# A change to a kernel

A Trainium2 kernel in raw Bass. Each change is traced through the code before it is run; then its result is given, and at the end why.

## The inputs

The reference program's inputs, by name, type and shape:

~~~text
x: float32 [6250, 256]
src: int32 [106250]
dst: int32 [106250]
edge_attr_16: float32 [106250, 16]
edge_attr_4: float32 [106250, 4]
edge_attr_64: float32 [106250, 64]
L0_gnn_W_up0: float32 [64, 64]
L0_gnn_W_up1: float32 [64, 64]
L0_gnn_M1: float32 [16, 64]
L0_gnn_M2: float32 [64, 64]
L0_gnn_M3: float32 [64, 64]
L0_gnn_M4: float32 [64, 256]
L0_gnn_W_lin0: float32 [64, 64]
L0_gnn_W_lin1: float32 [64, 64]
L0_gnn_Wsc0: float32 [64, 64]
L0_gnn_Wsc1: float32 [64, 64]
L0_gnn_Wc0: float32 [64, 5]
L0_gnn_Wc1: float32 [64, 4]
L0_gnn_WB0: float32 [64, 64]
L0_gnn_WB1: float32 [64, 64]
L0_gnn_gamma0: float32 [64]
L0_gnn_beta0: float32 [64]
L0_gnn_gamma1: float32 [64]
L1_gnn_W_src: float32 [256, 256]
L1_gnn_gamma: float32 [256]
L1_gnn_beta: float32 [256]
L2_gnn_W: float32 [256, 256]
L2_gnn_W_e: float32 [64, 256]
L2_gnn_att_src: float32 [8, 32]
L2_gnn_att_dst: float32 [8, 32]
L2_gnn_att_edge: float32 [8, 32]
L2_gnn_bias: float32 [256]
L2_gnn_gamma: float32 [256]
L2_gnn_beta: float32 [256]
L3_gnn_W: float32 [256, 256]
L3_gnn_att_src: float32 [8, 32]
L3_gnn_att_dst: float32 [8, 32]
L3_gnn_bias: float32 [256]
L3_gnn_gamma: float32 [256]
L3_gnn_beta: float32 [256]
~~~

## The kernel

This version passes the check below. Parts that the changes do not touch are left out, as marked.

~~~python
from contextlib import ExitStack
import numpy as np
import concourse.bass as bass
from concourse import mybir
F32 = mybir.dt.float32
BF16 = mybir.dt.bfloat16
I32 = mybir.dt.int32
ALU = mybir.AluOpType
ACT = mybir.ActivationFunctionType
AX = mybir.AxisListType
DVE = mybir.EngineType.DVE
PE = mybir.EngineType.PE
ds = bass.ds
P = 128
N, E, D = 6250, 106250, 256
NT = 49
LN = N - (NT - 1) * P
NP = NT * P
ET = 831
FT = ET - 1
LE = E - FT * P
ST = ET + NT
Z = 7
SP_ = Z * P
C = 64
H, CH = 8, 32
HW = CH + 1
TW = H * HW
G = 7
NG = NT // G
# ... lines 31 to 33 left out
EPS = 1e-5
U = 16
NB = ST // U
U2 = 10
# ... lines 38 to 43 stand in the diff
class Count:
    def __init__(self, sem):
        self.sem, self.base, self.n = sem, 0, 0
    def inc(self, ins, by=1):
        ins.then_inc(self.sem, by)
        self.n += by
        return ins
    def value(self):
        return self.base + self.n
    def set(self, base):
        self.base, self.n = base, 0
def scope(nc, sems, gathers=()):
    es = ExitStack()
# ... lines 57 to 106 left out
def reach(eng, sem, value):
    if not isinstance(value, int) or value > 0:
        eng.wait_ge(sem, value)
class Net:
    pass
def tiles(ap):
# ... lines 113 to 130 stand in the diff
        thr = sb("thr", [P, NT])
        onei = sb("onei", [P, NT], I32)
        ones1 = sb("ones1", [P, NT])
        svi = sb("svi", [P, Z], I32)
# ... lines 135 to 143 left out
        tf = sb("tf", [P, Z])
        ti = k.tile_of
# ... lines 146 to 148 left out
        srcf = sb("srcf", [P, Z, P])
        rel = sb("rel", [P, Z, P])
# ... lines 151 to 158 left out
        meta = sb("meta", [P, 4, Z])
        metaT = sb("metaT", [4 * Z, P])
        meta2 = sb("meta2", [P, 2, Z])
        metaT2 = sb("metaT2", [2 * Z, P])
        row = sb("row", [1, SP_])
        nextp = sb("nextp", [P, Z])
        by = sb("by", [NB, 5, U])
        lastp = sb("lastp", [NB, 1])
        big2 = sb("big2", [NB, NT])
# ... lines 168 to 202 stand in the diff
            sp.dma_start(k.meta[0:4].rearrange("a (m q) -> (a m) q", q=P), metaT[:, :]).then_inc(S["ms"], 16)
            sp.wait_ge(S["ms"], 16)
            sp.dma_start(row[:, :], k.meta[0:1]).then_inc(S["ml"], 16)
            sp.dma_start(nextp[:, 0:Z - 1], k.meta[1, 1:1 + (Z - 1) * P].rearrange("(m q) -> q m", q=P),
                         allow_slow_non_contiguous=True).then_inc(S["nx"], 16)
            sp.dma_start(nextp[0:P - 1, Z - 1:Z], k.meta[1, (Z - 1) * P + 1:SP_].rearrange("(m q) -> q m", q=P - 1),
                         allow_slow_non_contiguous=True).then_inc(S["nx"], 16)
            for a in range(3):
                sp.dma_start(by[:, a, :], k.meta[1 + a, 0:ST].rearrange("(b u) -> b u", u=U)).then_inc(S["hd"], 16)
            sp.dma_start(lastp[1:NB, :], k.meta[2, 0:ST].rearrange("(b u) -> b u", u=U)[0:NB - 1, U - 1:U],
                         allow_slow_non_contiguous=True).then_inc(S["hd"], 16)
            sp.wait_ge(S["sl"], 6)
            sp.dma_start(k.lines.rearrange("(m q) f -> q m f", q=P), lines[:, :, :]).then_inc(S["st"], 16)
            sp.wait_ge(S["me"], 2)
            sp.dma_start(k.meta[4:6].rearrange("a (m q) -> (a m) q", q=P), metaT2[:, :]).then_inc(S["ms"], 16)
            sp.wait_ge(S["ms"], 32)
            for a in (3, 4):
# ... lines 220 to 229 stand in the diff
            g.memset(k.ones[:, :], 1.0).then_inc(S["fill"], 1)
            c = Count(S["pool"])
            c.inc(g.iota(thri[:, :], pattern=[[P, NT]], base=0, channel_multiplier=0))
# ... lines 233 to 238 left out
            c.inc(g.memset(nextp[:, :], 0.0))
            c.inc(g.memset(lastp[:, :], -1.0))
            g.wait_ge(c.sem, 9)
# ... lines 242 to 294 stand in the diff
            def step(ins):
                c.inc(ins)
# ... lines 297 to 309 stand in the diff
            nc.vector.tensor_reduce(cnt[:, :], cmp[:, :, :], AX.X, ALU.add).then_inc(S["cnt"], 1)
            v.wait_ge(S["c"], 1)
            step(nc.vector.tensor_tensor(pos[:, :], ps[0][:, 0:NT], ones1[:, :], ALU.add))
            step(nc.vector.tensor_tensor(big[:, :, :], each(sv[:, :], 2, [P, Z, NT]), each(pos[:, :], 1, [P, Z, NT]),
                                         ALU.is_gt))
            step(nc.vector.tensor_reduce(xs[:, :], big[:, :, :], AX.X, ALU.add))
            step(nc.vector.tensor_tensor(big[:, :, :], each(sv[:, :], 2, [P, Z, NT]), each(pos[:, :], 1, [P, Z, NT]),
                                         ALU.is_equal))
# ... lines 318 to 324 stand in the diff
                                         each(thr[:, 1:NT], 1, [P, Z, NT - 1]), ALU.is_ge))
            step(nc.vector.tensor_reduce(jm[:, :], big[:, :, 1:NT], AX.X, ALU.add))
            step(nc.vector.scalar_tensor_tensor(out=use[:, :], in0=xs[:, :], scalar=float(P), in1=dstf[:, :, 1],
# ... lines 328 to 338 left out
            nc.vector.tensor_copy(relb[:, :, :], rel[:, :, :]).then_inc(S["sc"], 1)
            v.wait_ge(S["gr"], 16 * Z)
            nc.vector.tensor_copy(srcf[:, :, :], srci[:, :, :]).then_inc(S["gs"], 1)
# ... lines 342 to 344 left out
            c.inc(nc.vector.tensor_copy(meta[:, 0, :], jm[:, :]))
            c.inc(nc.vector.tensor_scalar(meta[:, 1, :], npen[:, :, 0], -1.0, None, ALU.mult))
            c.inc(nc.vector.tensor_copy(meta[:, 2, :], dstf[:, :, P]))
# ... lines 348 to 360 stand in the diff
            step(nc.vector.tensor_scalar(npen[:, :, P], nextp[:, :], -1.0, None, ALU.mult))
            for m in range(Z):
                c.inc(nc.vector.tensor_tensor_scan(run[:, 0, m, :], none[:, :], npen[:, m, 0:P], 0.0, ALU.add, ALU.max))
                step(nc.vector.tensor_tensor_scan(run[:, 1, m, :][:, ::-1], none[:, :], npen[:, m, 1:P + 1][:, ::-1], 0.0,
                                                  ALU.add, ALU.max))
            nc.vector.tensor_scalar(lines[:, :, 0:P + 1], npen[:, :, :], -1.0, None, ALU.mult).then_inc(S["sl"], 1)
            for a in range(2):
                nc.vector.tensor_scalar(lines[:, :, P + 1 + a * P:P + 1 + (a + 1) * P], run[:, a, :, :], -1.0, None,
                                        ALU.mult).then_inc(S["sl"], 1)
            nc.vector.tensor_scalar(meta2[:, 0, :], run[:, 0, :, P - 1], -1.0, None, ALU.mult).then_inc(S["sl"], 1)
            nc.vector.tensor_scalar(meta2[:, 1, :], run[:, 1, :, 0], -1.0, None, ALU.mult).then_inc(S["sl"], 1)
            nc.vector.tensor_tensor(lines[:, :, 3 * P + 1:LW], dstf[:, :, 1:P + 1], dstf[:, :, 2:P + 2], ALU.not_equal
# ... lines 373 to 380 stand in the diff
            v.wait_ge(S["ct"], 1)
            for a in range(2):
                rows_ = heads[:, a * H * K:(a + 1) * H * K].rearrange("b (h u) -> b h u", u=K)
                nc.vector.tensor_copy(rows_[:, :, 1 - a:K - a], each(by[:, 3 + a, :], 1, [NB, H, U])).then_inc(S["cv"], 1)
# ... lines 385 to 387 left out
                                                op0=ALU.mult, op1=ALU.add))
            nc.vector.tensor_scalar(heads[:, 2 * H * K:2 * H * K + P], k.iota[0:NB, :], lastp[:, 0:1], None,
                                    ALU.is_equal).then_inc(S["cv"], 1)
# ... lines 391 to 402 stand in the diff
        raw = es.enter_context(nc.sbuf_tensor(tag + "raw", [P, NT, 6], F32))
        mv = es.enter_context(nc.sbuf_tensor(tag + "mv", [P, NT, 2], F32))
        std = es.enter_context(nc.sbuf_tensor(tag + "std", [P, NT], F32))
        block = es.enter_context(nc.Block())
        @block.vector
        def _(v):
            for j in range(NT):
                nc.vector.bn_stats(raw[:, j, :], k.x[:, j, :]).then_inc(s[tag + "st"], 1)
# ... lines 411 to 414 left out
            nc.vector.tensor_scalar(k.rstd[:, :], mv[:, :, 1], EPS, None, ALU.add).then_inc(s[tag + "ep"], 1)
# ... lines 416 to 425 left out
def project(nc, k, tag, load_weights, weight_loads, outputs, width, split=False, att=None, self_score=False):
    names = ["w", "h", "tr", "ht", "mm", "o", "sum", "fold", "st0", "st1", "kp", "sc"]
    es, s = scope(nc, [tag + n for n in names])
    with es:
        S = {n: s[tag + n] for n in names}
        def sb(name, shape, dt=F32):
            return es.enter_context(nc.sbuf_tensor(tag + name, shape, dt))
        KP = 2 * H
        ow = TW + KP if att else width
        w = sb("w", [P, 2, width // 2 if split else ow])
        h = sb("hh", [P, 2, D])
        hT = sb("hT", [P, 2, 2, P])
        o = sb("o", [P, 2, ow])
        if att:
            vec = sb("vec", [P, 2, D])
            prod = sb("prod", [P, 2, 2, D])
            kept = sb("kept", [P, NT, KP])
            rest = sb("rest", [P, 2, NT, H])
        psT = es.enter_context(nc.psum_tensor(tag + "psT", [P, 2, 512], F32))
        psO = es.enter_context(nc.psum_tensor(tag + "psO", [P, 2, 512], F32))
        block = es.enter_context(nc.Block())
        stores = [S["st0"], S["st1"]]
# ... lines 448 to 467 left out
        def _(a):
            def work(t, b):
                reach(a, S["tr"], t - 1)
                hv, xv = h[:, b, :], k.x[:, t, :]
                sc, sh = k.rstd[:, t:t + 1], k.shift[:, t:t + 1]
                if split:
                    nc.scalar.activation(hv[:, 0:C], xv[:, 0:C], ACT.Relu, bias=sh, scale=sc)
                    nc.scalar.activation(hv[:, C:D].rearrange("p (x c) -> p x c", x=3),
                                         xv[:, C:D].rearrange("p (c x) -> p x c", x=3), ACT.Relu, bias=sh,
                                         scale=sc).then_inc(S["h"], 1)
                else:
                    nc.scalar.activation(hv, xv, ACT.Relu, bias=sh, scale=sc).then_inc(S["h"], 1)
# ... lines 480 to 501 left out
            def turn(t, b):
                pe.wait_ge(S["h"], t + 1)
                reach(pe, S["ht"], t - 1)
                for q in range(2):
                    ins = nc.tensor.transpose(psT[:, b, q * P:(q + 1) * P], h[:, b, q * P:(q + 1) * P], k.ident[:, :])
                ins.then_inc(S["tr"], 1)
            def multiply(t, b):
                pe.wait_ge(S["ht"], t + 1)
                reach(pe, S["o"], t - 1)
                for q in range(2):
                    if split:
                        ins = nc.tensor.matmul(psO[:, b, q * D:(q + 1) * D], hT[:, b, q, :], w[:, q, :],
                                               start=True, stop=True)
                    else:
                        ins = nc.tensor.matmul(psO[:, b, 0:ow], hT[:, b, q, :], w[:, q, :],
                                               start=(q == 0), stop=(q == 1))
                ins.then_inc(S["mm"], 1)
# ... lines 519 to 527 left out
                def of_heads(q):
                    return w[:, q, 0:TW].rearrange("p (h c) -> p h c", c=HW)
# ... lines 530 to 543 left out
            def copy(t, b):
                v.wait_ge(S["tr"], t + 1)
                reach(v, S["mm"], t - 1)
                nc.vector.tensor_copy(hT[:, b, :, :].rearrange("p q c -> p (q c)"),
                                      psT[:, b, 0:2 * P]).then_inc(S["ht"], 1)
            def keep(t, b):
                v.wait_ge(S["o"], t + 1)
                nc.vector.tensor_copy(kept[:, t, :], o[:, b, TW:TW + KP]).then_inc(S["kp"], 1)
# ... lines 552 to 558 left out
                def step(ins):
                    c.inc(ins)
                    v.wait_ge(c.sem, c.value())
# ... lines 562 to 572 left out
def aggregate(nc, k, tag, w_e, att_edge):
    names = ["idx0", "idx1", "idx2", "idx3", "sel", "off", "mm", "acc", "cl", "go", "deg", "w", "wz", "v", "lf0", "lf1", "lf2", "lf3", "ft", "fe", "em",
             "ev", "es0", "es1", "es2", "es3"]
    es, s = scope(nc, [tag + n for n in names], [(tag + n, k.gathered.pop()) for n in ("gat0", "gat1", "gat2", "gat3")])
    with es:
        S = {n: s[tag + n] for n in names + ["gat0", "gat1", "gat2", "gat3"]}
        def sb(name, shape, dt=F32):
            return es.enter_context(nc.sbuf_tensor(tag + name, shape, dt))
# ... lines 581 to 590 left out
        fold = sb("fold", [P, H])
# ... lines 592 to 612 left out
            def load(t, b, i, left):
                if later(i):
                    sp.wait_ge(r_sem[b], i * per)
                sp.dma_start(idx[b][:, :], k.src_of[:, ds(t * U2, U2)]).then_inc(i_sem[b], 16)
                if left and later(i):
                    sp.wait_ge(S["ft"], t - 3)
                if left == EU:
                    sp.dma_start(f[b][:, :, :], tiles(k.attr[ds(t * (EU * P), EU * P), :])).then_inc(f_sem[b], 16)
                elif left:
                    sp.dma_start(f[b][0:LE, 0, :], k.attr[FT * P:E, :]).then_inc(f_sem[b], 16)
# ... lines 623 to 637 left out
            def turn(t, b, i):
                pe.wait_ge(f_sem[b], i * 16 + 16)
                reach(pe, S["fe"], t)
                for n in range(EU // 2):
                    m = 0 if n < 3 else 1
                    ins = nc.tensor.transpose(psF[:, m, (n - 3 * m) * P:(n - 3 * m + 1) * P],
                                              f[b][:, 2 * n:2 * n + 2, :].rearrange("p u f -> p (u f)"), k.ident[:, :])
                ins.then_inc(S["ft"], 1)
# ... lines 646 to 737 left out
def convolve(nc, k, tag):
# ... lines 739 to 741 left out
    es, s = scope(nc, [tag + n for n in names], [(tag + n, k.gathered.pop()) for n in gats])
    QB = UC // 2
    EC = QB * P
    with es:
        S = {n: s[tag + n] for n in names + gats}
        def sb(name, shape, dt=F32):
            return es.enter_context(nc.sbuf_tensor(tag + name, shape, dt))
        def pt(name, shape):
            return es.enter_context(nc.psum_tensor(tag + name, shape, F32))
        idx = [sb(f"idx{b}", [P, UC], I32) for b in range(2)]
        rbf = [sb(f"rbf{b}", [P, UC, 16]) for b in range(2)]
        sh = [sb(f"sh{b}", [P, UC, 4]) for b in range(2)]
# ... lines 754 to 765 left out
        prod = sb("prod", [P, 2, 2, 4, 4, C])
        psM = pt("psM", [128, 2, 512])
        psT = pt("psT", [P, 2, 2, 2, D])
# ... lines 769 to 799 left out
            def load(t, b, i):
                if later(i):
                    for m in range(2):
                        sp.wait_ge(g_sem[b][m], i * 64)
                sp.dma_start(idx[b][:, :], k.src_of[:, ds(t * UC, UC)]).then_inc(i_sem[b], 16)
                if later(i):
                    sp.wait_ge(S["sk"], (t - 1) * 2)
                sp.dma_start(sh[b][:, :, :], k.sh_steps[ds(t * UC, UC), :].rearrange("t (e f) -> e t f", f=4)
                             ).then_inc(ls_sem[b], 16)
# ... lines 809 to 887 left out
            def turn(t, b, i):
                pe.wait_ge(lr_sem[b], i * 16 + 16)
                reach(pe, S["a3"], t - 1)
                nc.tensor.transpose(psM[:, b, 0:P], rbf[b][:, :, :].rearrange("p u f -> p (u f)"), k.ident[:, :]
                                    ).then_inc(S["rt"], 1)
# ... lines 893 to 1016 left out
    es, s = scope(nc, [tag + n for n in names])
    with es:
        S = {n: s[tag + n] for n in names}
        def sb(name, shape):
            return es.enter_context(nc.sbuf_tensor(tag + name, shape, F32))
# ... lines 1022 to 1024 left out
        skip = [sb(f"skip{b}", [P, 8, D]) for b in range(2)]
# ... lines 1026 to 1031 left out
        sq = sb("sq", [P, 2, 3, 512])
# ... lines 1033 to 1036 left out
        psT = pt("psT", [P, 2, 512])
        psL = pt("psL", [P, 4, 512])
        psO = pt("psO", [P, 2, 512])
# ... lines 1040 to 1066 left out
            def turn(g, h):
                reach(pe, S["at"], 2 * g + h)
                for j, t in enumerate(four(g, h)):
                    for q in range(2):
                        ins = nc.tensor.transpose(psT[:, q, j * P:(j + 1) * P], k.acc[:, t, q * P:(q + 1) * P],
                                                  k.ident[:, :])
                ins.then_inc(S["tr"], 1)
# ... lines 1074 to 1129 left out
            def step(ins):
                chain.inc(ins)
                v.wait_ge(chain.sem, chain.value())
# ... lines 1133 to 1180 left out
    es, s = scope(nc, [tag + n for n in names], [] if vectors else [(f"{tag}g{b}", k.gathered.pop()) for b in range(2)])
    with es:
        S = {n: s[tag + n] for n in names}
        if not vectors:
            S |= {f"g{b}": s[f"{tag}g{b}"] for b in range(2)}
        def sb(name, shape):
            return es.enter_context(nc.sbuf_tensor(tag + name, shape, F32))
# ... lines 1188 to 1191 left out
        scale = sb("scale", [P, D])
        std = sb("std", [P, D])
        h = sb("h", [P, 2, G, D])
        sq = sb("sq", [P, 2, G, D])
        tt = sb("tt", [P, 2, G, D])
        rdeg = sb("rdeg", [P, NT])
        ps = es.enter_context(nc.psum_tensor(tag + "ps", [P, 2, 512], F32))
# ... lines 1199 to 1339 left out
def gat(nc, k, tag, edge, own):
# ... lines 1341 to 1343 left out
    es, s = scope(nc, [tag + n for n in names], [(tag + f"ga{b}", k.gathered.pop()) for b in range(3)])
    with es:
        S = {n: s[tag + n] for n in names + ["ga0", "ga1", "ga2"]}
# ... lines 1347 to 1349 left out
        def sb(name, shape, dt=F32):
            return es.enter_context(nc.sbuf_tensor(tag + name, shape, dt))
        def pt(name, shape):
            return es.enter_context(nc.psum_tensor(tag + name, shape, F32))
# ... lines 1354 to 1358 left out
        hd = [sb(f"hd{b}", [1, HD]) for b in range(3)]
# ... lines 1360 to 1364 left out
        sc = sb("sc", [HU, P])
# ... lines 1366 to 1370 left out
        tf = sb("tf", [1, H, K])
        tb = sb("tb", [1, H, K])
        of = sb("of", [1, H, K])
        ob = sb("ob", [1, H, K])
        inc = sb("inc", [1, 2, HU])
# ... lines 1376 to 1380 left out
            me = sb("me", [HU, P])
        psE = pt("psE", [P, 512])
        psT = pt("psT", [HU, 512])
# ... lines 1384 to 1389 left out
        nextp, last = slice(1, P + 1), slice(3 * P + 1, LW)
# ... lines 1391 to 1443 left out
            def turn(t):
                pe.wait_ge(S["z"], t + 1)
                reach(pe, S["msg"], t * 2)
                nc.tensor.transpose(psT[:, 0:P], z[:, :, :].rearrange("p h u -> p (h u)"), k.ident[:, :]
                                    ).then_inc(S["zt"], 1)
# ... lines 1449 to 1664 left out
def attend(nc, k, tag, bias, gamma, beta, own, out=None):
    names = ["row", "ld0", "ld1", "h", "hb", "d", "ex", "t", "y", "sa", "ag", "ep", "sq", "sh", "n", "u", "x", "s0", "s1", "ag2", "gm"]
    es, s = scope(nc, [tag + n for n in names])
    with es:
        S = {n: s[tag + n] for n in names}
        def sb(name, shape):
            return es.enter_context(nc.sbuf_tensor(tag + name, shape, F32))
        AWD = TW + (H if own else 0)
        bias_row = sb("bias", [P, D])
# ... lines 1674 to 1678 left out
        raw = sb("raw", [P, 2, G, 6])
        mv = sb("mv", [P, 3, G, 2])
        var = sb("var", [P, 3, G])
        std = sb("std", [P, 3, G])
# ... lines 1683 to 1687 left out
            last = sb("last", [P, NT, H])
# ... lines 1689 to 1756 left out
        def _(v):
# ... lines 1758 to 1760 left out
                def step(ins):
                    c.inc(ins)
                    v.wait_ge(c.sem, c.value())
# ... lines 1764 to 1798 left out
                nc.vector.tensor_scalar(var[:, b, :], mv[:, b, :, 1], EPS, None, ALU.add).then_inc(S["ep"], 1)
            def scale(t, b):
# ... lines 1801 to 1821 left out
            v.wait_ge(S["x"], NG)
def build(nc, ins, out):
    k = Net()
    k.x_in, k.src, k.dst = ins["x"], ins["src"], ins["dst"]
    k.rbf, k.sh, k.attr = ins["edge_attr_16"], ins["edge_attr_4"], ins["edge_attr_64"]
    w0 = {n[7:]: a for n, a in ins.items() if n.startswith("L0_")}
    k.w = w0
    def dram(name, shape, dt=F32):
# ... lines 1830 to 1837 stand in the diff
    k.edge_steps = dram("edge_steps", [SP_, H * P])
    k.dst_rows = dram("dst_rows", [SP_, P], BF16)
    k.lines = dram("lines", [SP_, LW], BF16)
    k.heads = dram("heads", [NB, HD])
    k.meta = dram("meta", [6, SP_])
    k.table = dram("rows", [NP, D])
    k.skip = dram("skip", [NP, D])
    k.sender_rows = dram("sender_rows", [NP, TW])
# ... lines 1846 to 1852 stand in the diff
        k.node_tile = sb("node_tile", [1, SP_], I32)
        k.node_of = sb("node_of", [1, NB * (U + 1)], I32)
        k.tile_of = sb("tile_of", [P, Z], I32)
        k.mask = sb("mask", [P, NB])
        k.ident = sb("ident", [P, P])
        k.ones = sb("ones", [P, P])
        k.iota = sb("iota", [P, P])
        k.lane = sb("lane", [P, 1])
        k.rstd = sb("rstd", [P, NT])
        k.shift = sb("shift", [P, NT])
# ... lines 1863 to 1877 stand in the diff
            batch_norm(nc, k, "b0", [(0, w0["gamma0"])] + [(C * n, w0["gamma1"]) for n in (1, 2, 3)],
                       [(0, w0["beta0"])], vectors=True)
        row_stats(nc, k, "n1")
        def plain(sp, w, sem):
            for q in range(2):
                sp.dma_start(w[:, q, 0:D], ins["L1_gnn_W_src"][q * P:(q + 1) * P, :]).then_inc(sem, 16)
        def by_heads(name):
            def load(sp, w, sem):
                for q in range(2):
                    sp.dma_start(w[:, q, 0:TW].rearrange("p (h c) -> p h c", c=HW)[:, :, 0:CH],
                                 ins[name][q * P:(q + 1) * P, :].rearrange("p (h c) -> p h c", c=CH)).then_inc(sem, 16)
            return load
        project(nc, k, "p1", plain, 2, [(k.table, 0, D)], D)
        with nc.sbuf_tensor("acc1", [P, NT, D + 1], F32) as k.acc:
            aggregate(nc, k, "g1", ins["L2_gnn_W_e"], ins["L2_gnn_att_edge"])
            batch_norm(nc, k, "b1", [(0, ins["L1_gnn_gamma"])], [(0, ins["L1_gnn_beta"])], vectors=False)
        for layer in (2, 3):
            g = {n[7:]: a for n, a in ins.items() if n.startswith(f"L{layer}_")}
            last = layer == 3
            row_stats(nc, k, f"n{layer}")
            project(nc, k, f"p{layer}", by_heads(f"L{layer}_gnn_W"), 2, [(k.sender_rows, 0, TW)], None,
                    att=(g["att_src"], g["att_dst"]), self_score=last)
            with nc.sbuf_tensor(f"acc{layer}", [P, NT, TW + (H if last else 0)], F32) as k.acc:
# ... lines 1901 to 1914 left out
~~~

## The check

Each version is built for the chip and then run in the instruction-level simulator with its race detector on. The run must end, and the outputs must be finite and agree with the reference within bounds. A version can fail by a data race, a semaphore race, a deadlock, NaN or inf, wrong values, a read of memory that it has not written, or a refusal by the build. The simulator fills memory that was never written with NaN and refuses most reads of bytes that still belong to an earlier tile. The race detector takes semaphore waits and drains, with what follows from them, as order. Queue order serves between TensorE's matmuls and transposes, except in the row-tile case below; on another engine it does not order a compute instruction's write after an earlier compute instruction's read, whatever the distance. It also counts as data races, when nothing orders them, two engines on one PSUM bank and 32-partition quadrant, reads included; two matmuls from different row tiles of one tiling mode into one bank and quadrant; and two Pool instructions in which different Q7 cores both read or both write the same 16 partitions, the cores being counted from each operand's start partition. A wait on an engine's compute instruction covers its earlier compute instructions. Most reads of SBUF or PSUM bytes last written under another tensor's name are refused, padding included.

## Change 1, to the kernel above

~~~diff
--- before.py
+++ after.py
@@ -38,6 +38,7 @@
 NB2 = ST // U2
 UC = 8
 NBC = ST // UC
+SECOND, THIRD = 7, 21
 EU = 10
 LW = 4 * P + 1
 HD = 2 * H * (U + 1) + P + 1
@@ -113,18 +114,169 @@
     return ap.rearrange("(t p) f -> p t f", p=P)
 def wide(t):
     return t.rearrange("p a d -> p (a d)")
-def prepare(nc, k):
+class Projection:
+    names = ["w", "fold", "st", "ag", "ep", "sq", "rc", "h", "tr", "ht", "mm", "o", "st0", "st1", "kp", "sum", "sc"]
+    def __init__(self, nc, k, tag, s, es, outputs, width, split=False, att=None, self_score=False):
+        self.nc, self.k, self.outputs, self.split, self.att, self.self_score = nc, k, outputs, split, att, self_score
+        self.S = {n: s[tag + n] for n in self.names}
+        def sb(name, shape):
+            return es.enter_context(nc.sbuf_tensor(tag + name, shape, F32))
+        KP = 2 * H
+        self.ow = TW + KP if att else width
+        self.w = sb("w", [P, 2, width // 2 if split else self.ow])
+        self.raw = sb("raw", [P, G, 6])
+        self.mv = sb("mv", [P, 2, G, 2])
+        self.var = sb("var", [P, 2, G])
+        self.std = sb("std", [P, 2, G])
+        self.h = sb("hh", [P, 2, D])
+        self.hT = sb("hT", [P, 2, 2, P])
+        self.o = sb("o", [P, 2, G, self.ow])
+        if att:
+            self.vec = sb("vec", [P, 2, D])
+            self.prod = sb("prod", [P, 2, 2, D])
+            self.kept = sb("kept", [P, NT, KP])
+            self.rest = sb("rest", [P, 2, NT, H])
+        self.psT = es.enter_context(nc.psum_tensor(tag + "psT", [P, 2, 512], F32))
+        self.psO = es.enter_context(nc.psum_tensor(tag + "psO", [P, 2, 512], F32))
+        self.stores = [self.S["st0"], self.S["st1"]]
+    def load(self, eng, load_weights):
+        load_weights(eng, self.w, self.S["w"])
+        if self.att:
+            for q in range(2):
+                eng.dma_start(self.vec[:, q, :], self.att[q].rearrange("h c -> (h c)").partition_broadcast(P)
+                              ).then_inc(self.S["w"], 16)
+    def moments(self, v, t):
+        nc, S, b = self.nc, self.S, t % 2
+        for g in range(G):
+            ins = nc.vector.bn_stats(self.raw[:, g, :], self.k.x[:, t * G + g, :])
+        ins.then_inc(S["st"], 1)
+        v.wait_ge(S["st"], t + 1)
+        for g in range(G):
+            ins = nc.vector.bn_aggr(self.mv[:, b, g, :], self.raw[:, g, :])
+        ins.then_inc(S["ag"], 1)
+        v.wait_ge(S["ag"], t + 1)
+        nc.vector.tensor_scalar(self.var[:, b, :], self.mv[:, b, :, 1], EPS, None, ALU.add).then_inc(S["ep"], 1)
+    def root(self, a, t):
+        a.wait_ge(self.S["ep"], t + 1)
+        self.nc.scalar.activation(self.std[:, t % 2, :], self.var[:, t % 2, :], ACT.Sqrt).then_inc(self.S["sq"], 1)
+    def norm(self, v, t):
+        nc, S, k, at = self.nc, self.S, self.k, slice(t * G, (t + 1) * G)
+        v.wait_ge(S["sq"], t + 1)
+        nc.vector.reciprocal(k.rstd[:, at], self.std[:, t % 2, :]).then_inc(S["rc"], 1)
+        v.wait_ge(S["rc"], 2 * t + 1)
+        nc.vector.scalar_tensor_tensor(out=k.shift[:, at], in0=self.mv[:, t % 2, :, 0], scalar=-1.0, in1=k.rstd[:, at],
+                                       op0=ALU.mult, op1=ALU.mult).then_inc(S["rc"], 1)
+    def work(self, a, n):
+        nc, S, k = self.nc, self.S, self.k
+        a.wait_ge(S["rc"], 2 * (n // G) + 2)
+        reach(a, S["tr"], n - 1)
+        hv, xv = self.h[:, n % 2, :], k.x[:, n, :]
+        sc, sh = k.rstd[:, n:n + 1], k.shift[:, n:n + 1]
+        if self.split:
+            nc.scalar.activation(hv[:, 0:C], xv[:, 0:C], ACT.Relu, bias=sh, scale=sc)
+            nc.scalar.activation(hv[:, C:D].rearrange("p (x c) -> p x c", x=3),
+                                 xv[:, C:D].rearrange("p (c x) -> p x c", x=3), ACT.Relu, bias=sh, scale=sc
+                                 ).then_inc(S["h"], 1)
+        else:
+            nc.scalar.activation(hv, xv, ACT.Relu, bias=sh, scale=sc).then_inc(S["h"], 1)
+    def turn(self, pe, n):
+        pe.wait_ge(self.S["h"], n + 1)
+        reach(pe, self.S["ht"], n - 1)
+        for q in range(2):
+            ins = self.nc.tensor.transpose(self.psT[:, n % 2, q * P:(q + 1) * P], self.h[:, n % 2, q * P:(q + 1) * P],
+                                           self.k.ident[:, :])
+        ins.then_inc(self.S["tr"], 1)
+    def copy(self, eng, n, scalar=False):
+        eng.wait_ge(self.S["tr"], n + 1)
+        reach(eng, self.S["mm"], n - 1)
+        to, of = self.hT[:, n % 2, :, :].rearrange("p q c -> p (q c)"), self.psT[:, n % 2, 0:2 * P]
+        if scalar:
+            self.nc.scalar.activation(to, of, ACT.Copy).then_inc(self.S["ht"], 1)
+        else:
+            self.nc.vector.tensor_copy(to, of).then_inc(self.S["ht"], 1)
+    def multiply(self, pe, n):
+        nc, b = self.nc, n % 2
+        pe.wait_ge(self.S["ht"], n + 1)
+        reach(pe, self.S["o"], n - 1)
+        for q in range(2):
+            if self.split:
+                ins = nc.tensor.matmul(self.psO[:, b, q * D:(q + 1) * D], self.hT[:, b, q, :], self.w[:, q, :],
+                                       start=True, stop=True)
+            else:
+                ins = nc.tensor.matmul(self.psO[:, b, 0:self.ow], self.hT[:, b, q, :], self.w[:, q, :],
+                                       start=(q == 0), stop=(q == 1))
+        ins.then_inc(self.S["mm"], 1)
+    def evacuate(self, a, n):
+        nc, S, t = self.nc, self.S, n // G
+        a.wait_ge(S["mm"], n + 1)
+        if n % G == 0:
+            reach(a, self.stores[t % 2], t // 2 * (16 * len(self.outputs)))
+            if self.att:
+                reach(a, S["kp"], t - 1)
+        ov = self.o[:, t % 2, n % G, :]
+        if self.split:
+            pv = self.psO[:, n % 2, :].rearrange("p (k q c) -> p q k c", k=2, q=2)
+            ov = ov[:, 0:2 * D].rearrange("p (q k c) -> p q k c", k=2, q=2)
+            nc.scalar.activation(ov[:, 0], pv[:, 0], ACT.Copy)
+            nc.scalar.activation(ov[:, 1], pv[:, 1], ACT.Copy).then_inc(S["o"], 1)
+        else:
+            nc.scalar.activation(ov, self.psO[:, n % 2, 0:self.ow], ACT.Copy).then_inc(S["o"], 1)
+    def store(self, eng, t):
+        eng.wait_ge(self.S["o"], (t + 1) * G)
+        for table, off, wd in self.outputs:
+            eng.dma_start(tiles(table[t * G * P:(t + 1) * G * P, :]), self.o[:, t % 2, :, off:off + wd]
+                          ).then_inc(self.stores[t % 2], 16)
+    def stored(self, eng):
+        for b in range(2):
+            eng.wait_ge(self.stores[b], 16 * len(self.outputs) * ((NG + 1 - b) // 2))
+    def fold(self, v):
+        nc, S, w = self.nc, self.S, self.w
+        v.wait_ge(S["w"], 16 * 4)
+        def of_heads(q):
+            return w[:, q, 0:TW].rearrange("p (h c) -> p h c", c=HW)
+        for q in range(2):
+            for a in range(2):
+                nc.vector.tensor_tensor(self.prod[:, q, a, :].rearrange("p (h c) -> p h c", c=CH), of_heads(q)[:, :, 0:CH],
+                                        self.vec[:, a, :].rearrange("p (h c) -> p h c", c=CH), ALU.mult
+                                        ).then_inc(S["sum"], 1)
+        v.wait_ge(S["sum"], 4)
+        for q in range(2):
+            for to, a in ((of_heads(q)[:, :, CH], 0), (w[:, q, TW:TW + H], 1), (w[:, q, TW + H:TW + 2 * H], 0)):
+                nc.vector.tensor_reduce(to, self.prod[:, q, a, :].rearrange("p (h c) -> p h c", c=CH), AX.X, ALU.add
+                                        ).then_inc(S["fold"], 1)
+    def keep(self, v, t):
+        v.wait_ge(self.S["o"], (t + 1) * G)
+        self.nc.vector.tensor_copy(self.kept[:, t * G:(t + 1) * G, :], self.o[:, t % 2, :, TW:self.ow]
+                                   ).then_inc(self.S["kp"], 1)
+    def scores(self, v):
+        nc, k, c, rest = self.nc, self.k, Count(self.S["sc"]), self.rest
+        def step(ins):
+            c.inc(ins)
+            v.wait_ge(c.sem, c.value())
+        v.wait_ge(self.S["kp"], NG)
+        a_dst = self.kept[:, :, 0:H]
+        step(nc.vector.tensor_copy(k.recv[:, :, 0:H], a_dst))
+        step(nc.vector.tensor_tensor(rest[:, 0], a_dst, k.recv[:, :, 0:H], ALU.subtract))
+        step(nc.vector.tensor_copy(k.recv[:, :, H:2 * H], rest[:, 0]))
+        step(nc.vector.tensor_tensor(rest[:, 1], rest[:, 0], k.recv[:, :, H:2 * H], ALU.subtract))
+        step(nc.vector.tensor_copy(k.recv[:, :, 2 * H:3 * H], rest[:, 1]))
+        if self.self_score:
+            step(nc.vector.tensor_tensor(rest[:, 0], a_dst, self.kept[:, :, H:2 * H], ALU.add))
+            step(nc.vector.scalar_tensor_tensor(out=k.own[:, :, :], in0=rest[:, 0], scalar=0.2, in1=rest[:, 0],
+                                                op0=ALU.mult, op1=ALU.max))
+def prepare(nc, k, load_weights):
     names = ["ld", "pd", "fill", "pool", "lf", "cnt", "c", "tile", "step", "gx", "gs", "f", "tr", "ev", "mt", "me", "ms",
-             "ml", "nx", "pn", "sc", "sl", "st", "hd", "v", "ct", "cv", "e0", "e1", "w0", "w1", "d"]
-    es, s = scope(nc, ["prep_" + n for n in names],
-                  [("prep_" + n, k.gathered.pop()) for n in ("gd", "gr", "g0", "g1")])
+             "ml", "nx", "pn", "sc", "sl", "st", "hd", "v", "ct", "cv", "pa", "xl", "tl", "fx"]
+    soft = ["gd", "gr"] + [n + str(b) for n in "ge" for b in range(3)]
+    es, s = scope(nc, ["prep_" + n for n in names] + ["p0" + n for n in Projection.names],
+                  [("prep_" + n, k.gathered.pop()) for n in soft])
     with es:
-        S = {n: s["prep_" + n] for n in names + ["gd", "gr", "g0", "g1"]}
+        S = {n: s["prep_" + n] for n in names + soft}
         def sb(name, shape, dt=F32):
             return es.enter_context(nc.sbuf_tensor("prep_" + name, shape, dt))
         dstn = sb("dstn", [83, 10, P], I32)
         lastf = sb("lastf", [83, 10])
-        zero = sb("zero", [1, 118 * 16])
+        zero = sb("zero", [1, P])
         pad = sb("pad", [1, P], I32)
         neg = sb("neg", [1, 1], I32)
         thri = sb("thri", [P, NT], I32)
@@ -168,35 +320,37 @@
         ct = sb("ct", [NB, 1])
         heads = sb("heads", [NB, HD])
         usew = sb("usew", [NB, P])
-        extra = [sb(f"extra{b}", [P, P * 16]) for b in range(2)]
-        extrs = [sb(f"extrs{b}", [P, P * 4]) for b in range(2)]
-        ps = [es.enter_context(nc.psum_tensor(f"prep_ps{i}", [P, 512], F32)) for i in range(8)]
+        whole = sb("whole", [P, Z], I32)
+        tailed = sb("tailed", [P, 2])
+        tail = [sb("tailr", [P, LE * 16]), sb("tails", [P, LE * 4])]
+        extra = [sb(f"extra{b}", [P, P * 16]) for b in range(3)]
+        extrs = [sb(f"extrs{b}", [P, P * 4]) for b in range(3)]
+        ps = [es.enter_context(nc.psum_tensor(f"prep_ps{i}", [P, 512], F32)) for i in range(4)]
+        pj = Projection(nc, k, "p0", s, es, [(k.table, 0, D), (k.skip, D, D)], 2 * D, split=True)
         block = es.enter_context(nc.Block())
         @block.sync
         def _(sp):
-            sp.dma_start(dstn[:, :, :], k.dst[0:FT * P].rearrange("(q r p) -> q r p", r=10, p=P)).then_inc(S["ld"], 16)
-            sp.dma_start(k.x[:, 0:NT - 1, :], tiles(k.x_in[0:(NT - 1) * P, :])).then_inc(S["st"], 16)
-            sp.dma_start(k.src_tab[0:FT, :], k.src[0:FT * P].rearrange("(t p) -> t p", p=P)).then_inc(S["pd"], 16)
-            sp.dma_start(k.dst_tab[0:FT, 1:P + 1], k.dst[0:FT * P].rearrange("(t p) -> t p", p=P)).then_inc(S["pd"], 16)
-            sp.dma_start(k.dst_tab[1:ET, 0:1], k.dst[0:FT * P].rearrange("(t p) -> t p", p=P)[:, P - 1:P],
-                         allow_slow_non_contiguous=True).then_inc(S["pd"], 16)
-            sp.dma_start(k.dst_tab[0:FT - 1, P + 1:P + 2], k.dst[0:FT * P].rearrange("(t p) -> t p", p=P)[1:FT, 0:1],
-                         allow_slow_non_contiguous=True).then_inc(S["pd"], 16)
-            sp.dma_start(k.dst_tab[FT - 1:FT, P + 1:P + 2], k.dst[FT * P:FT * P + 1].unsqueeze(0)).then_inc(S["pd"], 16)
-            sp.dma_start(k.src_tab[FT:ET, 0:LE], k.src[FT * P:E].unsqueeze(0)).then_inc(S["pd"], 16)
-            sp.dma_start(k.dst_tab[FT:ET, 1:LE + 1], k.dst[FT * P:E].unsqueeze(0)).then_inc(S["pd"], 16)
-            sp.wait_ge(S["fill"], 5)
-            sp.dma_start(k.x[0:LN, NT - 1, :], k.x_in[(NT - 1) * P:N, :]).then_inc(S["st"], 16)
-            sp.dma_start(k.src_tab[FT:ET, LE:P], zero[0:1, 0:P - LE].bitcast(I32)).then_inc(S["pd"], 16)
-            sp.dma_start(k.dst_tab[FT:ET, LE + 1:P + 2], pad[0:1, 0:P + 1 - LE]).then_inc(S["pd"], 16)
-            sp.dma_start(k.dst_tab[0:1, 0:1], neg[0:1, 0:1]).then_inc(S["pd"], 16)
-            for tab, ap, n in ((k.rbf_tab, k.rbf, 16), (k.sh_tab, k.sh, 4)):
-                flat_ = "(a b c) -> a b c"
-                sp.dma_start(tab[0:FT, :].rearrange("t f -> (t f)").rearrange(flat_, a=16, b=83),
-                             ap[0:FT * P, :].rearrange("e f -> (e f)").rearrange(flat_, a=16, b=83)).then_inc(S["d"], 16)
-                sp.dma_start(tab[FT:ET, 0:LE * n], ap[FT * P:E, :].rearrange("e f -> (e f)").unsqueeze(0)
-                             ).then_inc(S["d"], 16)
-                sp.dma_start(tab[FT:ET, LE * n:P * n], zero[0:1, 0:(P - LE) * n]).then_inc(S["d"], 16)
+            rows_of = "(q r p) -> q r p"
+            sp.dma_start(dstn[0:80, :, :], k.dst[0:800 * P].rearrange(rows_of, r=10, p=P)).then_inc(S["ld"], 16)
+            sp.dma_start(dstn[80:83, :, :], k.dst[800 * P:FT * P].rearrange(rows_of, r=10, p=P)).then_inc(S["ld"], 16)
+            for off in (0, 2):
+                if off:
+                    sp.wait_ge(S["pa"], 32)
+                for lo, hi in ((1, 817), (817, FT)):
+                    e0 = lo * P - 1 + off
+                    sp.dma_start(k.dst_tab[lo:hi, off:off + P], k.dst[e0:e0 + (hi - lo) * P].rearrange("(t p) -> t p", p=P)
+                                 ).then_inc(S["pd" if off else "pa"], 16)
+                if not off:
+                    sp.dma_start(k.src_tab[0:FT, :], k.src[0:FT * P].rearrange("(t p) -> t p", p=P)).then_inc(S["pd"], 16)
+                    sp.dma_start(k.dst_tab[0:1, 1:P + 2], k.dst[0:P + 1].unsqueeze(0)).then_inc(S["pd"], 16)
+                    sp.dma_start(k.dst_tab[FT:ET, 0:LE + 1], k.dst[FT * P - 1:E].unsqueeze(0)).then_inc(S["pd"], 16)
+                    sp.dma_start(k.src_tab[FT:ET, 0:LE], k.src[FT * P:E].unsqueeze(0)).then_inc(S["pd"], 16)
+                    sp.wait_ge(S["fill"], 5)
+                    sp.dma_start(k.src_tab[FT:ET, LE:P], zero[0:1, 0:P - LE].bitcast(I32)).then_inc(S["pd"], 16)
+                    sp.dma_start(k.dst_tab[FT:ET, LE + 1:P + 2], pad[0:1, 0:P + 1 - LE]).then_inc(S["pd"], 16)
+                    sp.dma_start(k.dst_tab[0:1, 0:1], neg[0:1, 0:1]).then_inc(S["pd"], 16)
+            for t_, ap in zip(tail, (k.rbf, k.sh)):
+                sp.dma_start(t_[:, :], ap[FT * P:E, :].rearrange("e f -> (e f)").partition_broadcast(P)).then_inc(S["tl"], 16)
             sp.wait_ge(S["sc"], 2)
             sp.dma_start(k.dst_rows.rearrange("(m q) p -> q m p", q=P), relb[:, :, :]).then_inc(S["st"], 16)
             sp.wait_ge(S["me"], 1)
@@ -220,10 +374,12 @@
                 sp.dma_start(by[:, a, :], k.meta[1 + a, 0:ST].rearrange("(b u) -> b u", u=U)).then_inc(S["hd"], 16)
             sp.wait_ge(S["cv"], 4)
             sp.dma_start(k.heads, heads[:, :]).then_inc(S["st"], 16)
-            sp.wait_ge(S["st"], 16 * 5)
+            sp.wait_ge(S["st"], 16 * 3)
+            pj.stored(sp)
         @block.gpsimd
         def _(g):
             g.memset(k.x[:, NT - 1, :], 0.0).then_inc(S["fill"], 1)
+            g.memset(pj.w[:, :, :], 0.0).then_inc(pj.S["fold"], 1)
             g.memset(zero[:, :], 0.0).then_inc(S["fill"], 1)
             g.memset(pad[:, :], PAD).then_inc(S["fill"], 1)
             g.memset(neg[:, :], -1).then_inc(S["fill"], 1)
@@ -242,53 +398,86 @@
             c.inc(g.affine_select(out=k.ident[:, :], in_=k.ident[:, :], compare_op=ALU.not_equal, fill=1.0,
                                   base=0, pattern=[[-1, P]], channel_multiplier=1))
             g.wait_ge(S["tile"], 1)
-            g.wait_ge(S["pd"], 16 * 10)
+            g.wait_ge(S["pd"], 16 * 9)
             for m in range(Z):
                 at = bass.IndirectOffsetOnAxis(ap=ti[:, m:m + 1], axis=0)
                 g.indirect_dma_start(dsti[:, m, :], None, k.dst_tab, at).then_inc(S["gd"], 16)
             for m in range(Z):
                 at = bass.IndirectOffsetOnAxis(ap=ti[:, m:m + 1], axis=0)
                 g.indirect_dma_start(srci[:, m, :], None, k.src_tab, at).then_inc(S["gr"], 16)
-            g.wait_ge(S["d"], 16 * 6)
+            def put(m):
+                b = m % 3
+                g.wait_ge(S[f"g{b}"], 32 * (m // 3 + 1))
+                if m == Z - 1:
+                    g.wait_ge(S["fx"], 2)
+                g.dma_start(k.rbf_steps[m * P:(m + 1) * P, :], extra[b][:, :]).then_inc(S[f"e{b}"], 16)
+                g.dma_start(k.sh_steps[m * P:(m + 1) * P, :], extrs[b][:, :]).then_inc(S[f"e{b}"], 16)
             for m in range(Z):
-                b = m % 2
-                at = bass.IndirectOffsetOnAxis(ap=ti[:, m:m + 1], axis=0)
-                if m >= 2:
-                    g.wait_ge(S[f"e{b}"], 32 * (m // 2))
-                g.indirect_dma_start(extra[b][:, :], None, k.rbf_tab, at).then_inc(S[f"g{b}"], 16)
-                g.indirect_dma_start(extrs[b][:, :], None, k.sh_tab, at).then_inc(S[f"g{b}"], 16)
+                b = m % 3
+                at = bass.IndirectOffsetOnAxis(ap=whole[:, m:m + 1], axis=0)
+                if m >= 3:
+                    g.wait_ge(S[f"e{b}"], 32 * (m // 3))
+                for to, ap in ((extra, k.rbf), (extrs, k.sh)):
+                    g.indirect_dma_start(to[b][:, :], None, ap[0:FT * P, :].rearrange("(t p) f -> t (p f)", p=P), at
+                                         ).then_inc(S[f"g{b}"], 16)
+                if m >= 1:
+                    put(m - 1)
+            put(Z - 1)
+            for b in range(3):
+                g.wait_ge(S[f"e{b}"], 32 * ((Z + 2 - b) // 3))
         @block.scalar
         def _(a):
-            for m in range(Z):
-                b = m % 2
-                a.wait_ge(S[f"g{b}"], 32 * (m // 2 + 1))
-                a.dma_start(k.rbf_steps[m * P:(m + 1) * P, :], extra[b][:, :]).then_inc(S[f"e{b}"], 16)
-                a.dma_start(k.sh_steps[m * P:(m + 1) * P, :], extrs[b][:, :]).then_inc(S[f"e{b}"], 16)
-            a.wait_ge(S["e0"], 32 * 4)
-            a.wait_ge(S["e1"], 32 * 3)
+            a.dma_start(k.x[:, 0:NT - 1, :], tiles(k.x_in[0:(NT - 1) * P, :])).then_inc(S["xl"], 16)
+            a.wait_ge(S["fill"], 5)
+            a.wait_ge(pj.S["fold"], 1)
+            a.dma_start(k.x[0:LN, NT - 1, :], k.x_in[(NT - 1) * P:N, :]).then_inc(S["xl"], 16)
+            pj.load(a, load_weights)
+            pj.root(a, 0)
+            pj.root(a, 1)
+            for n in range(NT + 2):
+                if n < NT:
+                    pj.work(a, n)
+                if n >= 2:
+                    pj.evacuate(a, n - 2)
+                    if (n - 2) % G == G - 1:
+                        pj.store(a, (n - 2) // G)
+                if n % G == 3 and 2 <= n // G + 1 < NG:
+                    pj.root(a, n // G + 1)
         @block.tensor
         def _(pe):
+            def turned():
+                pe.wait_ge(S["gs"], 1)
+                for m in range(Z):
+                    nc.tensor.transpose(ps[m // 4][:, m % 4 * P:(m % 4 + 1) * P], srcf[:, m, :], k.ident[:, :])
+                pe.wait_ge(S["sc"], 1)
+                for m in range(Z):
+                    nc.tensor.transpose(ps[2 + m // 4][:, m % 4 * P:(m % 4 + 1) * P], rel[:, m, :], k.ident[:, :])
+                pe.wait_ge(S["mt"], 1)
+                nc.tensor.transpose(ps[1][0:4 * Z, 3 * P:4 * P], meta[:, :, :].rearrange("p a m -> p (a m)"),
+                                    k.ident[:, :]).then_inc(S["tr"], 1)
+            def turned2():
+                pe.wait_ge(S["mt"], 2)
+                nc.tensor.transpose(ps[0][0:2 * Z, 0:P], meta2[:, :, :].rearrange("p a m -> p (a m)"), k.ident[:, :]
+                                    ).then_inc(S["tr"], 1)
+            def turned3():
+                pe.wait_ge(S["ct"], 2)
+                nc.tensor.transpose(ps[2][0:1, 0:NB], ct[:, :], k.ident[0:NB, 0:NB])
+                nc.tensor.transpose(ps[2][:, 64:64 + NB], usew[:, :], k.ident[0:NB, 0:NB]).then_inc(S["tr"], 1)
             pe.wait_ge(S["pool"], 10)
             pe.wait_ge(S["fill"], 5)
             pe.wait_ge(S["cnt"], 1)
             nc.tensor.matmul(ps[0][:, 0:NT], k.ones[0:83, :], cnt[:, :], start=True, stop=True).then_inc(S["c"], 1)
-            pe.wait_ge(S["gs"], 1)
-            for m in range(Z):
-                ins = nc.tensor.transpose(ps[2 + m // 4][:, m % 4 * P:(m % 4 + 1) * P], srcf[:, m, :], k.ident[:, :])
-            ins.then_inc(S["tr"], 1)
-            pe.wait_ge(S["sc"], 1)
-            for m in range(Z):
-                ins = nc.tensor.transpose(ps[4 + m // 4][:, m % 4 * P:(m % 4 + 1) * P], rel[:, m, :], k.ident[:, :])
-            ins.then_inc(S["tr"], 1)
-            pe.wait_ge(S["mt"], 1)
-            nc.tensor.transpose(ps[1][0:4 * Z, 0:P], meta[:, :, :].rearrange("p a m -> p (a m)"), k.ident[:, :]
-                                ).then_inc(S["tr"], 1)
-            pe.wait_ge(S["mt"], 2)
-            nc.tensor.transpose(ps[6][0:2 * Z, 0:P], meta2[:, :, :].rearrange("p a m -> p (a m)"), k.ident[:, :]
-                                ).then_inc(S["tr"], 1)
-            pe.wait_ge(S["ct"], 2)
-            nc.tensor.transpose(ps[7][0:1, 0:NB], ct[:, :], k.ident[0:NB, 0:NB]).then_inc(S["tr"], 1)
-            nc.tensor.transpose(ps[7][:, 64:64 + NB], usew[:, :], k.ident[0:NB, 0:NB]).then_inc(S["tr"], 1)
+            turned()
+            pe.wait_ge(pj.S["w"], 16 * 8)
+            for n in range(NT + 1):
+                if n < NT:
+                    pj.turn(pe, n)
+                if n >= 1:
+                    pj.multiply(pe, n - 1)
+                if n == SECOND:
+                    turned2()
+                if n == THIRD:
+                    turned3()
         @block.vector
         def _(v):
             c = Count(S["v"])
@@ -297,13 +486,22 @@
                 v.wait_ge(c.sem, c.value())
             def each(t, n, m):
                 return t.unsqueeze(n).broadcast_to(m)
+            def project(n0, n1):
+                for n in range(n0, n1):
+                    pj.copy(v, n)
+                    t = n // G
+                    if n % G == G - 1 and t + 2 < NG:
+                        v.wait_ge(S["xl"], 32)
+                        pj.moments(v, t + 2)
+                    if n % G == 3 and 2 <= t + 1 < NG:
+                        pj.norm(v, t + 1)
             v.wait_ge(S["pool"], 9)
             c.inc(nc.vector.tensor_copy(thr[:, :], thri[:, :]))
             c.inc(nc.vector.tensor_copy(ones1[:, :], onei[:, :]))
             c.inc(nc.vector.tensor_copy(sv[:, :], svi[:, :]))
             c.inc(nc.vector.tensor_copy(k.iota[:, :], ioti[:, :]))
             c.inc(nc.vector.tensor_copy(k.lane[:, :], pi[:, :]))
-            v.wait_ge(S["ld"], 16)
+            v.wait_ge(S["ld"], 32)
             step(nc.vector.tensor_copy(lastf[:, :], dstn[:, :, P - 1]))
             step(nc.vector.tensor_tensor(cmp[:, :, :], each(lastf[:, :], 1, [83, NT, 10]),
                                          each(thr[0:83, :], 2, [83, NT, 10]), ALU.is_lt))
@@ -318,7 +516,14 @@
             step(nc.vector.tensor_reduce(ise[:, :], big[:, :, :], AX.X, ALU.add))
             step(nc.vector.tensor_tensor(tf[:, :], sv[:, :], xs[:, :], ALU.subtract))
             step(nc.vector.tensor_tensor(tf[:, :], tf[:, :], ise[:, :], ALU.subtract))
+            nc.vector.tensor_scalar(whole[:, :], tf[:, :], float(FT - 1), None, ALU.min)
             nc.vector.tensor_scalar(ti[:, :], tf[:, :], float(ET - 1), None, ALU.min).then_inc(S["tile"], 1)
+            nc.vector.tensor_scalar(tailed[:, 0:1], tf[:, Z - 1:Z], float(FT), None, ALU.is_ge)
+            step(nc.vector.tensor_scalar(tailed[:, 1:2], tf[:, Z - 1:Z], float(FT), None, ALU.is_lt))
+            v.wait_ge(S["xl"], 16)
+            for t in range(2):
+                pj.moments(v, t)
+                pj.norm(v, t)
             v.wait_ge(S["gd"], 16 * Z)
             step(nc.vector.tensor_copy(dstf[:, :, :], dsti[:, :, :]))
             step(nc.vector.tensor_tensor(big[:, :, 1:NT], dstf[:, :, 1:2].broadcast_to([P, Z, NT - 1]),
@@ -348,13 +553,12 @@
             step(nc.vector.tensor_scalar(meta[:, 3, :], use[:, :], LOW, None, ALU.mult))
             v.sem_inc(S["mt"], 1)
             v.wait_ge(S["tr"], 1)
-            c.inc(nc.vector.tensor_copy(k.src_of[:, 0:4 * P], ps[2][:, 0:4 * P]))
-            c.inc(nc.vector.tensor_copy(k.src_of[:, 4 * P:Z * P], ps[3][:, 0:3 * P]))
-            v.wait_ge(S["tr"], 2)
-            c.inc(nc.vector.tensor_copy(k.dst_in[:, 0:4 * P], ps[4][:, 0:4 * P]))
-            c.inc(nc.vector.tensor_copy(k.dst_in[:, 4 * P:Z * P], ps[5][:, 0:3 * P]))
-            v.wait_ge(S["tr"], 3)
-            nc.vector.tensor_copy(metaT[:, :], ps[1][0:4 * Z, 0:P]).then_inc(S["me"], 1)
+            nc.vector.tensor_copy(metaT[:, :], ps[1][0:4 * Z, 3 * P:4 * P]).then_inc(S["me"], 1)
+            c.inc(nc.vector.tensor_copy(k.src_of[:, 0:4 * P], ps[0][:, 0:4 * P]))
+            c.inc(nc.vector.tensor_copy(k.src_of[:, 4 * P:Z * P], ps[1][:, 0:3 * P]))
+            c.inc(nc.vector.tensor_copy(k.dst_in[:, 0:4 * P], ps[2][:, 0:4 * P]))
+            c.inc(nc.vector.tensor_copy(k.dst_in[:, 4 * P:Z * P], ps[3][:, 0:3 * P]))
+            project(0, SECOND)
             v.wait_ge(S["ml"], 16)
             c.inc(nc.vector.tensor_copy(k.node_tile[:, :], row[:, :]))
             v.wait_ge(S["nx"], 32)
@@ -373,8 +577,9 @@
                                     ).then_inc(S["sl"], 1)
             v.wait_ge(S["sl"], 6)
             v.sem_inc(S["mt"], 1)
-            v.wait_ge(S["tr"], 4)
-            nc.vector.tensor_copy(metaT2[:, :], ps[6][0:2 * Z, 0:P]).then_inc(S["me"], 1)
+            v.wait_ge(S["tr"], 2)
+            nc.vector.tensor_copy(metaT2[:, :], ps[0][0:2 * Z, 0:P]).then_inc(S["me"], 1)
+            project(SECOND, THIRD)
             K = U + 1
             nc.vector.memset(heads[:, 0:2 * H * K], LOW).then_inc(S["ct"], 1)
             v.wait_ge(S["hd"], 16 * 6)
@@ -391,12 +596,21 @@
             nc.vector.tensor_scalar(heads[:, HD - 1:HD], by[:, 0, 0:1], -1.0, None, ALU.is_ge).then_inc(S["cv"], 1)
             step(nc.vector.tensor_copy(usew[:, :].rearrange("b (h u) -> b h u", u=U), each(by[:, 2, :], 1, [NB, H, U])))
             v.sem_inc(S["ct"], 1)
-            v.wait_ge(S["tr"], 6)
+            v.wait_ge(S["tr"], 3)
             nt = k.node_of[:, :].rearrange("o (b u) -> o b u", u=U + 1)
             c.inc(nc.vector.tensor_copy(nt[:, :, 0:U], row[:, 0:ST].rearrange("o (b u) -> o b u", u=U)))
             c.inc(nc.vector.memset(nt[:, NB - 1:NB, U], 0))
-            c.inc(nc.vector.tensor_copy(nt[:, 0:NB - 1, U], ps[7][0:1, 1:NB]))
-            step(nc.vector.tensor_copy(k.mask[:, :], ps[7][:, 64:64 + NB]))
+            c.inc(nc.vector.tensor_copy(nt[:, 0:NB - 1, U], ps[2][0:1, 1:NB]))
+            step(nc.vector.tensor_copy(k.mask[:, :], ps[2][:, 64:64 + NB]))
+            project(THIRD, NT - G)
+            v.wait_ge(S[f"g{(Z - 1) % 3}"], 32 * ((Z - 1) // 3 + 1))
+            v.wait_ge(S["tl"], 32)
+            for t_, to, n in zip(tail, (extra, extrs), (LE * 16, LE * 4)):
+                last = to[(Z - 1) % 3][:, 0:n]
+                step(nc.vector.tensor_scalar(t_[:, :], t_[:, :], tailed[:, 0:1], None, ALU.mult))
+                nc.vector.scalar_tensor_tensor(out=last, in0=last, scalar=tailed[:, 1:2], in1=t_[:, :], op0=ALU.mult,
+                                               op1=ALU.add).then_inc(S["fx"], 1)
+            project(NT - G, NT)
 def row_stats(nc, k, tag):
     es, s = scope(nc, [tag + n for n in ("st", "ag", "ep", "sq", "rc")])
     with es:
@@ -1830,8 +2044,6 @@
         return nc.dram_tensor(name, shape, dt).ap()
     k.src_tab = dram("src_tab", [ET, P], I32)
     k.dst_tab = dram("dst_tab", [ET, P + 2], I32)
-    k.rbf_tab = dram("rbf_tab", [ET, P * 16])
-    k.sh_tab = dram("sh_tab", [ET, P * 4])
     k.rbf_steps = dram("rbf_steps", [SP_, P * 16])
     k.sh_steps = dram("sh_steps", [SP_, P * 4])
     k.edge_tab = dram("edge_tab", [ET + 1, H * P])
@@ -1846,7 +2058,7 @@
     with ExitStack() as es:
         def sb(name, shape, dt=F32):
             return es.enter_context(nc.sbuf_tensor(name, shape, dt))
-        k.gathered = [es.enter_context(nc.semaphore(f"gathered{b}")) for b in range(20)]
+        k.gathered = [es.enter_context(nc.semaphore(f"gathered{b}")) for b in range(24)]
         k.x = sb("x_nodes", [P, NT, D])
         k.src_of = sb("src_of", [P, SP_], I32)
         k.dst_in = sb("dst_in", [P, SP_])
@@ -1863,15 +2075,13 @@
         k.deg = sb("deg", [P, NT])
         k.recv = sb("recv", [P, NT, 3 * H], BF16)
         k.own = sb("own", [P, NT, H])
-        prepare(nc, k)
-        row_stats(nc, k, "n0")
         def weights0(sp, w, sem):
             for q in range(2):
                 for o, n in ((0, 0 if q == 0 else 1), (1, 1)):
                     for m, name in enumerate(("W_up", "Wsc")):
                         sp.dma_start(w[o * C:(o + 1) * C, q, m * 128 + o * C:m * 128 + (o + 1) * C],
                                      w0[f"{name}{n}"]).then_inc(sem, 16)
-        project(nc, k, "p0", weights0, 8, [(k.table, 0, D), (k.skip, D, D)], 2 * D, split=True)
+        prepare(nc, k, weights0)
         with nc.sbuf_tensor("acc0", [P, NT, D], F32) as k.acc:
             convolve(nc, k, "c0")
             contract(nc, k, "t0")
~~~

### Trace

1. The diff, hunk by hunk.
 - Constants: `SECOND, THIRD = 7, 21`.
 - `Projection`: layer 0's statistics and projection as methods, with buffers `raw`, `mv`, `var`, `std`, `h`, `hT`, `o` and PSUM `psT`, `psO`.
 - `prepare` head: semaphores `pa`, `xl`, `tl`, `fx`, three `g`/`e` pairs; `zero` shrinks; `whole`, `tailed`, `tail` are new; `extra`/`extrs` go to three; `ps` goes from 8 to 4.
 - Sync: `dstn` and `dst_tab` loads are reshaped, the `k.x` loads leave, the tail loads arrive.
 - Pool: memset of `pj.w`, gathers straight from the inputs, stores through `put`.
 - Scalar: `k.x` loads, weights, projection work.
 - Tensor and vector: projection interleaved, `ps` indices and `tr` counts renumbered, tail repair.
 - Build: `rbf_tab`/`sh_tab` go, 24 gather semaphores, `row_stats` "n0" and the first `project` go.

2. Statistics buffers. `raw` is single: `bn_aggr` of t is followed by `v.wait_ge(S["ag"], t + 1)`, so the next `bn_stats` cannot overtake it. `mv[:, b]` is rewritten by moments(t+2) after norm(t) has read it. Does anything order that? The `S["st"]` wait inside moments(t+2) follows norm(t) on the same engine and covers it. `var[b]` is rewritten after norm(t) waited `sq`. `std[b]` is rewritten by root(t+2) after `ep` t+3, which covers norm(t)'s reciprocal. These close.

3. Projection pipeline. PE at n runs turn(n), which needs `ht` n-1, then multiply(n-1), which needs `ht` n and `o` n-2. Scalar at n runs work(n), which needs `tr` n-1, then evacuate(n-2). At n=2, work(2) needs `tr` 1, and evacuate(0) needs `mm` 1, given at PE n=1 after copy(0). At n=10, root(2) needs `ep` 3 from moments(2), run after copy(6). Vector's norm(2) after copy(10) needs `sq` 3, and work(14) needs `rc` 6 from it. At the end, moments(6) follows copy(34), norm(6) follows copy(38), and work(42) needs `rc` 14. No cycle.

4. The PE insertions. `turned2` follows turn(7) and multiply(6). multiply(6) needs `ht` 7, supplied by `project(0, SECOND)`, after which vector proceeds to `mt` 2. `turned3` follows multiply(20), which needs `ht` 21, supplied by `project(7, 21)`. Vector then reaches `ct` 2 without a further PE result. turn(21) needs `h` 22, and work(21) needs `rc` 8 from norm(3) at n=17. This does not deadlock.

5. PSUM. There are 4 `ps` banks plus 2 for `psT` and 2 for `psO`, eight in all. `ps[0]` first holds the count, read by vector before `gs` lets PE rewrite it. `ps[1]` holds three transposes at columns 0 to 383 and meta at 384 to 511. Vector reads only after `tr` 1, which comes on the last of them; matmuls complete in program order. `ps[0]` is rewritten after `mt` 2, which follows a `sl` wait covering the copies. `ps[2]` is rewritten after `ct` 2, following `step`. No bank meeting is found.

6. Sync's table writes. `off=0` writes rows 1 to 829, columns 0 to 127; `off=2` rewrites columns 2 to 129 after `sp.wait_ge(S["pa"], 32)`, the total of both earlier DMAs. Rows 0 and 830 are separate. The last `off=2` element is index 106240, below E. `pd` receives 7 DMAs in the first trip and 2 in the second, matching `16 * 9`. The pads use 118 and 119 of 128. `ld` gets 32 and its wait is 32. These close.

7. Gathers. `whole` is written before `ti`, whose `tile` increment covers it. For m=3 the gather waits `e0` 32; for m=6 it waits `e0` 64. `put(m)` waits `g` 32*(m//3+1), with no later gather into that slot issued before the matching `e` wait. Final `e` totals are 96, 64, 64, as `32 * ((Z + 2 - b) // 3)` gives.

8. Tail. Step numbers with tf >= 830 are at least 830, so they lie in m=6 (768 to 895). Vector waits `g0` 96 and `tl` 32, both totals, then does `t*flag0` and `row*flag1 + t`. `put(6)` waits `fx` 2. `tailed` was covered by its `step`. Columns past LE in the tail now hold row 829's finite values instead of zeros; whether the pad mask removes them rests on consumer lines left out, though `dst_tab` still carries PAD there.

9. Node loads. Scalar issues `a.dma_start(k.x[:, 0:NT - 1, :], ...).then_inc(S["xl"], 16)`, then waits only `fill` 5 and `fold` 1, both raised by Pool memsets, and issues `a.dma_start(k.x[0:LN, NT - 1, :], ...).then_inc(S["xl"], 16)`. Nothing waits on `xl` between them. Vector waits `v.wait_ge(S["xl"], 16)` before moments(0), and 32 only before moments(2). Can the 16 be made up by the second DMA?

10. Both DMAs can be in flight at once, and their increments add to 32. The Trainium skill's DMA page says completion is not FIFO per issuing engine, and that two in-flight DMAs on one semaphore let a wait pass before the first has landed. The second has LN = 106 partitions. The largest divisor of 106 up to 16 is 2, so at most k = 2 engines carry it and the sequencer writes at least 14 at once; two early completions of the first load bring 16.

11. Could vector's position save it? Before that wait vector depends on `ld`, Pool's iotas and one count matmul, none of which waits for the first `k.x` load. Pool's memsets gate the second issue but do not order it after the first's completion. So the wait at 16 can be met by either DMA's increments. The other shared semaphores are waited at their totals in flight: `pa` 32, `pd` 144, `tl` 32, `nx` 32.

12. Remaining places. `pj.w` is zeroed before its loads by `a.wait_ge(pj.S["fold"], 1)`, and PE waits `w` 128 for all eight; with q=0 giving 2+2 and q=1 giving 2+2, the count is eight. Nobody else touches this `fold`. Stores: group 2 waits `st0` 32, group 6 waits 96, and `pj.stored` takes 128 and 96. `o` [P,2,7,512] takes 28672 bytes per partition; the full space total depends on lines left out.

13. Weighing: the pipeline, PSUM and tail are ordered. The `xl` wait at 16 is an ambiguous wait on every schedule in which the second load is issued before the first lands, and no printed line excludes it. The unordered read of `k.x` by `bn_stats` is its consequence; the semaphore fault lies at the wait itself and is met first. The forecast is a semaphore race on `xl`.

Verdict before the run: it fails with a semaphore race (chance of passing: 15 in 100).

### Result

The version failed with a semaphore race.

~~~text
SemaphoreRace: DVE (I-1077) waits for semaphore $152 prep_xl >= 16, which can be met by Activation (I-231) (incremented it to 16) and also by Activation (I-234) (incremented it to 32): on hardware the wait may pass after either.
~~~

## Trying a fix

Steps 9 to 11 found this: `DVE (I-1077)` is the wait on `prep_xl` for 16, and `Activation (I-231)` and `(I-234)` are the two `k.x` loads. The wait must ask for their total, 32; both issue without vector's help, so no semaphore or scalar wait is needed.

~~~diff
--- before.py
+++ after.py
@@ -521,5 +521,5 @@
             nc.vector.tensor_scalar(tailed[:, 0:1], tf[:, Z - 1:Z], float(FT), None, ALU.is_ge)
             step(nc.vector.tensor_scalar(tailed[:, 1:2], tf[:, Z - 1:Z], float(FT), None, ALU.is_lt))
-            v.wait_ge(S["xl"], 16)
+            v.wait_ge(S["xl"], 32)
             for t in range(2):
                 pj.moments(v, t)
~~~

Only the two loads raise `xl`, so 32 can be met only when both have landed, and every `bn_stats` follows it. The second load needs `fill` 5 and `fold` 1, both from Pool memsets that wait for nothing, so no deadlock arises. No buffer or count changes. The remaining risk is a fault hidden behind the first: the left-out consumers must tolerate row 829's values past `LE`, and left-out lines may hold another race. Chance of passing: 82 in 100.

The patched version passed the check.

The run confirms that waiting for both loads' total clears the race, and that the patched version meets the check's value bounds; it was not run on a chip. The patch cures the fault but adds more order than needed: `moments(0)` reads tiles 0 to 6 and now also waits for the load of tile 48, so that overlap is given up. The total was therefore not the only cure, as the try's "must" says: a semaphore of its own for the second load, waited for in `project`, would also name each load. The later wait for 32 in `project` is now redundant. The forecast's doubt about left-out consumers was a guess.

## Why change 1 failed

The message says that the wait at 16 may pass after either load, and the rule behind it is in the Trainium skill's DMA page: completion is not FIFO per issuing engine, and two DMAs in flight on one semaphore can fill each other's count, so a wait below their joint total names neither. A chip could therefore read `k.x` before it landed; not run. Before the change both `k.x` loads raised `st`, which sync waited for only at its total, `16 * 5`, at the end of `prepare`, ahead of `row_stats`.

The trace in hindsight. The forecast was right. Steps 9 to 11 decided it. Recounted, 106 = 2 × 53, so k is at most 2 and at least 14 increments come at once, as step 10 says. Also recounted: `pd` 7 + 2 = 9 loads, `e` totals 96, 64, 64, and `o` at 28672 bytes.

Step 11's "The other shared semaphores are waited at their totals in flight" also holds for semaphores that it does not list. `hd` gets four increments of 16, then two more for `for a in (3, 4)`, and its wait is `16 * 6`. Before its slot is reused, `e0` is waited at 32 and 64 of 96, and each is the total issued by then, because each next store follows such a wait.

Step 8's doubt about the tail columns rests on left-out lines; the patched version keeps that code and passed, so its values meet the check's bounds.

To carry over. When two DMAs, from one queue or from two, raise the same semaphore, check every wait for a count below their joint total. Such a wait is safe if it asks for the full count of the first and the second DMA is ordered after the wait, or after the increments of the first that the wait counts; if the second is ordered after neither, the wait does not show that the first has landed.
